# A change to a kernel

A Trainium2 kernel in raw Bass. Each change is traced through the code before it is run; then its result is given, and at the end why.

## The inputs

From the reference program:

~~~python
kernel_name = 'mk_macaron_d2_jaxref_r4_a55e92'
~~~

The reference program's inputs, by name, type and shape:

~~~text
L0_attn_x: float32 [8, 1024, 256]
L0_attn_W_qkv: float32 [256, 768]
L0_attn_W_o: float32 [256, 256]
L0_ffn_W_r: float32 [256, 256]
L0_ffn_W_k: float32 [256, 256]
L0_ffn_W_v: float32 [256, 256]
L0_ffn_mu_r: float32 [256]
L0_ffn_mu_k: float32 [256]
L1_attn_Wq: float32 [256, 256]
L1_attn_Wk: float32 [256, 256]
L1_attn_Wv: float32 [256, 256]
L1_attn_Wo: float32 [256, 256]
L1_ffn_W: float32 [256, 256]
L1_ffn_Wp: float32 [64, 256]
L1_ffn_bp: float32 [64]
L1_ffn_sim: float32 [64, 4]
L1_ffn_temp: float32 [1]
L1_ffn_Wd0: float32 [1, 256]
L1_ffn_Wu0: float32 [256, 1]
L1_ffn_Wd1: float32 [2, 256]
L1_ffn_Wu1: float32 [256, 2]
L1_ffn_Wd2: float32 [4, 256]
L1_ffn_Wu2: float32 [256, 4]
L1_ffn_Wd3: float32 [8, 256]
L1_ffn_Wu3: float32 [256, 8]
~~~

## The kernel

This version passes the check below. Parts that the changes do not touch are left out, as marked.

~~~python
import math
from contextlib import ExitStack
import numpy as np
import concourse.bass as bass
from concourse import mybir
F32 = mybir.dt.float32
F32R = mybir.dt.float32r
I32 = mybir.dt.int32
BF16 = mybir.dt.bfloat16
ALU = mybir.AluOpType
ACT = mybir.ActivationFunctionType
AX = mybir.AxisListType.X
P = 128
B, T, D = 8, 1024, 256
NB = B
H, DK = 16, 16
NT = T // P
KT = D // P
NP2 = NT // 2
CH = 512
NC = T // CH
G = 4
NG = H // G
HP = 32
# ... lines 25 to 34 left out
TERMS = 4
MROW = TERMS * DK
SROWS = MROW + 2
VP = DK + 1
VW = H * VP
NPX = 4
NSLOT = 5
ND = 6
def rope_table():
    inv = (1.0 / np.float32(10000.0) ** (np.arange(0, DK, 2, dtype=np.float32) / np.float32(DK))).astype(np.float32)
# ... lines 45 to 51 stand in the diff
        def sb(name, shape, dt=F32):
            return ctx.enter_context(nc.sbuf_tensor(name, shape, dt))
        def sem(name):
            return ctx.enter_context(nc.semaphore(name))
        wr0, wk0, wv0, wq1, wk1, wv1, wf1 = (
            sb(n, [P, KT, D]) for n in ("wr0", "wk0", "wv0", "wq1", "wk1", "wv1", "wf1"))
        wqkv = sb("wqkv", [P, KT, 3 * D])
        wo0 = sb("wo0", [P, KT, D])
# ... lines 60 to 67 left out
        maskneg = sb("maskneg", [P, CH], BF16)
        mask01 = sb("mask01", [P, P])
        hmask = sb("hmask", [P, H // KT])
        pmask = sb("pmask", [P, 2])
        bdmask = sb("bdmask", [P, H // KT, DK])
# ... lines 73 to 76 left out
        xnT = [sb(f"xnT{c}", [P, KT, PAD + CH])[:] for c in range(NC)]
        stq = [sb(f"stq{i}", [P, 2, T], F32R)[:] for i in range(NSLOT)]
        stk = [sb(f"stk{i}", [P, 2, T], F32R)[:] for i in range(NSLOT)]
        vsm = sb("vsm", [P, NT, VW + DK])
        pexp = sb("pexp", [P, NPX, 2, CH])
        ypv = sb("ypv", [P, NC, CH])
        yst = sb("yst", [P, NC, 4, G * DK])
        yrec = sb("yrec", [P, NC, G, G])
# ... lines 85 to 88 left out
        stats = sb("stats", [P, 2 * NC, 4, 6])
        mv = sb("mv", [P, 2 * NC, 4, 2])
        varep = sb("varep", [P, 2 * NC, 4])
        rstd = sb("rstd", [P, 2 * NC, 4])
        kvar = sb("kvar", [P, 4, H])
        krs = sb("krs", [P, 4, H])
# ... lines 95 to 99 left out
        def ar(at, *shape):
            n = math.prod(shape)
            at = int(at * KB)
            v = arena[:, at:at + n]
            names = "abcd"[:len(shape)]
            return v.rearrange(f"p ({' '.join(names)}) -> p {' '.join(names)}", **dict(zip(names[1:], shape[1:]))) if len(shape) > 1 else v
        qT = ar(0, KT, CH)
        kh = ar(4, 4, D)
        ksq = ar(8, 2, D)
        vlin = ar(10, 4, H // 2, 3 * DK)
        khT = ar(16, KT, CH)
        yT = khT
        qbd = ar(20, 2, KT, 2, P)
        ssb = ar(24, 2, KT, P)
        smask = ar(26, KT, P)
        scm = ar(27, G, CH)
        xmA = ar(35, 2, KT, D)
        kact = xmA
        xmB = ar(39, 2, KT, D)
        th = xmB
        xns = ar(35, 4, D)
        vst = ar(39, 4, H, VP)
        ktmp = ar(43.25, 4, H)
# ... lines 123 to 129 stand in the diff
        rlo = ar(28, 2, CH)
        xnsq = ar(16, 4, D)
        yG = [ar(0, 4, D), ar(4, 4, D)]
        xnsG = yG
        yT1 = [ar(16, KT, CH), ar(20, KT, CH)]
        xnTG = yT1
        xt = ar(27, NC, 4, D)
        raw = ar(0, 8, KT, D)
        rawp = ar(18, D)
        rawd = ar(19, D)
        rawu = ar(20, KT, 4, HP)
        rsim = ar(22, 16, NE)
        rbp = ar(23, P)
        kmean = ar(24, KT, H)
        ones = ar(25, P)
        rawu1 = ar(26, KT, 16)
        bank = [ctx.enter_context(nc.psum_tensor(f"bank{i}", [P, 2 * CH], F32)) for i in range(4)]
        def ps(i, n=1):
            return bank[i // 2][:, (i % 2) * CH:(i % 2) * CH + n * CH]
# ... lines 149 to 152 left out
        w_mem, w_pool, w_norm, w_tm, w_zeroq = sem("w_mem"), sem("w_pool"), sem("w_norm"), sem("w_tm"), sem("w_zeroq")
        w_tr, w_cp, w_cpa, w_rtr = sem("w_tr"), sem("w_cp"), sem("w_cpa"), sem("w_rtr")
# ... lines 155 to 157 left out
        rope_d = nc.inline_tensor(rope_table(), name="rope_table").ap()
        q_d = nc.dram_tensor("q_halves", (NB * 4 * P, T), F32).ap()
        k_d = nc.dram_tensor("k_halves", (NB * 4 * P, T), F32).ap()
        v_d = nc.dram_tensor("v_rows", (NB * T, VW), F32).ap()
        y_d = nc.dram_tensor("y_rows", (NB * T, D), F32).ap()
        x_d = nc.dram_tensor("x_rows", (NB * T, D), F32).ap()
        zero_d = nc.inline_tensor(np.zeros((2, 2 * T), np.float32), name="zero_rows").ap()
        WDVE = ((0, wr0), (1, wk0), (2, wv0), (3, wq1), (4, wk1))
        WACT = ((5, wv1), (6, wf1), (7, wo1))
        with nc.allow_non_contiguous_dma(reason="small weights, once"), nc.Block() as block:
# ... lines 168 to 189 left out
            def _(pool):
# ... lines 191 to 203 left out
                select(maskneg[:, CH - P:CH], ALU.is_ge, MASKED, 0, [[-1, P]], 1).then_inc(w_pool, 1)
                select(mask01[:], ALU.is_ge, 0.0, 0, [[1, P]], -1).then_inc(w_pool, 1)
                select(hmask[:], ALU.is_ge, 0.0, 0, [[-DK, H // KT]], 1).then_inc(w_pool, 1)
# ... lines 207 to 209 left out
                select(hmask[:], ALU.is_ge, 0.0, DK - 1, [[DK, H // KT]], -1).then_inc(w_pool, 1)
# ... lines 211 to 213 left out
                nc.gpsimd.memset(vsm[:, :, VW:VW + DK], 0.0)
                for e in range(NE):
                    nc.gpsimd.memset(first[:, e:e + 1], float(NE - e)).then_inc(w_pool, 1)
                pool.wait_ge(w_pool, 10 + NE)
                for i in range(2):
                    nc.gpsimd.memset(stq[i][MROW:P].bitcast(F32), 0.0).then_inc(w_zeroq, 1)
                    pool.wait_ge(w_zeroq, i + 1)
                pool.wait_ge(w_ssum, 1)
# ... lines 222 to 230 stand in the diff
                    pe.wait_ge(w_raw[m], 16)
                    for k in range(KT):
                        for o in range(KT):
                            last = nc.tensor.transpose(dst[:, k * D + o * P:k * D + (o + 1) * P], raw[:, m, o, k * P:(k + 1) * P],
                                                       ident[:])
                    last.then_inc(w_tr, 1)
                pe.wait_ge(w_pool, 6)
                for m in range(3):
                    turn(m, ps(m))
                pe.wait_ge(w_sq, 1)
                mm(ps(3)[0:PROJ, 0:NE], ones[0:PROJ, 0:PROJ], rsim[0:PROJ, 3], start=True, stop=True).then_inc(w_sum, 1)
                pe.wait_ge(w_rep, 1)
                for k in range(KT):
                    nc.tensor.transpose(ps(7)[:, k * PROJ:(k + 1) * PROJ], rawp[0:PROJ, k * P:(k + 1) * P],
                                        ident[0:PROJ, 0:PROJ])
                    nc.tensor.transpose(ps(7)[:, 128 + 16 * k:144 + 16 * k], rawd[0:16, k * P:(k + 1) * P],
                                        ident[0:16, 0:16])
                    last = nc.tensor.transpose(ps(7)[:, 160 + k * P:160 + (k + 1) * P],
                                               rawu[:, k].rearrange("p j r -> p (j r)"), ident[:])
                last.then_inc(w_rtr, 1)
# ... lines 251 to 265 stand in the diff
                act.dma_start(rawp[0:PROJ], a["L1_ffn_Wp"]).then_inc(w_rt, 16)
                act.dma_start(rsim[0:PROJ, 0], a["L1_ffn_sim"]).then_inc(w_rt, 16)
                act.dma_start(rsim[0:PROJ, 1, 0:1], a["L1_ffn_temp"].partition_broadcast(PROJ)).then_inc(w_rt, 16)
                act.dma_start(rsim[0:PROJ, 2, 0:1], a["L1_ffn_bp"].rearrange("(p o) -> p o", o=1)).then_inc(w_rt, 16)
                act.wait_ge(w_mem, 1)
                r0 = 0
                for e, r in enumerate(RANKS):
                    act.dma_start(rawd[r0:r0 + r], a[f"L1_ffn_Wd{e}"]).then_inc(w_du, 16)
# ... lines 274 to 279 left out
                for m, w in WACT:
                    act.wait_ge(w_tr, m + 1)
                    nc.scalar.copy(w[:].rearrange("p k c -> p (k c)"), ps(m % 7)).then_inc(w_cpa, 1)
            @block.vector
            def _(dve):
                for st in stk[0:3]:
                    nc.vector.memset(st[MROW:P].bitcast(F32), 1.0)
# ... lines 287 to 289 left out
                nc.vector.tensor_tensor(rsim[0:PROJ, 3], rsim[0:PROJ, 0], rsim[0:PROJ, 0], ALU.mult).then_inc(w_sq, 1)
                dve.wait_ge(w_pool, 5)
                nc.vector.tensor_scalar(rbp[0:PROJ, :], ones[0:PROJ, :], rsim[0:PROJ, 2, 0:1], None, ALU.mult).then_inc(w_rbp, 1)
                def place(m, w):
                    dve.wait_ge(w_tr, m + 1)
                    if m in (3, 4):
                        for k in range(KT):
                            last = nc.vector.tensor_copy(w[:, k].rearrange("p (o i h) -> p o i h", o=2, i=DK // 2),
                                                         ps(m)[:, k * D:(k + 1) * D].rearrange("p (h i o) -> p o i h", o=2, i=DK // 2))
                    else:
                        last = nc.vector.tensor_copy(w[:].rearrange("p k c -> p (k c)"), ps(m))
                    last.then_inc(w_cp, 1)
# ... lines 302 to 305 left out
                nc.vector.tensor_copy(rawu[:, :, :, 0:NR], rawu1[:, :, 0:NR].unsqueeze(2).broadcast_to([P, KT, 4, NR])).then_inc(w_rep, 1)
                place(*WDVE[2])
                dve.wait_ge(w_sum, 1)
                nc.vector.tensor_copy(rsim[0:PROJ, 5], ps(3)[0:PROJ, 0:NE]).then_inc(w_ssum, 1)
                dve.wait_ge(w_qkv, 16)
                wk = wqkv[:, :, D:2 * D].rearrange("p k (h d) -> p k h d", h=H)
# ... lines 312 to 314 left out
                nc.vector.tensor_copy(wroute[:, :, 0:PROJ], ps(7)[:, 0:128].rearrange("p (k c) -> p k c", k=KT))
                nc.vector.tensor_copy(wroute[:, :, PROJ:PROJ + NR], ps(7)[:, 128:160].rearrange("p (k c) -> p k c", k=KT)[:, :, 0:NR])
                nc.vector.tensor_copy(wup[:], ps(7)[:, 160:160 + D])
                dve.wait_ge(w_exp, 1)
                dve.wait_ge(w_norm, 2)
                nc.vector.scalar_tensor_tensor(out=rsim[0:PROJ, 6], in0=rsim[0:PROJ, 0], scalar=rsim[0:PROJ, 4, 0:1],
                                               in1=rsim[0:PROJ, 5], op0=ALU.mult, op1=ALU.mult).then_inc(w_sim, 1)
                dve.wait_ge(w_mean, KT)
                for k in range(KT):
                    nc.vector.scalar_tensor_tensor(out=wk[:, k], in0=kmean[:, k].unsqueeze(2).broadcast_to([P, H, DK]),
                                                   scalar=-1.0 / DK, in1=wk[:, k], op0=ALU.mult, op1=ALU.add)
                for m, w in WDVE[3:5]:
                    place(m, w)
                dve.wait_ge(w_pool, 10)
                nc.vector.reduce_sum(pmask[:], hmask[:].rearrange("p (i a) -> p a i", a=2), AX)
# ... lines 330 to 337 stand in the diff
        stream_names = "ln rs xn xu es ep ea".split()
# ... lines 339 to 345 stand in the diff
        for n in chunk_names:
            s[n] = [sem(f"{n}{c}") for c in range(NC)]
        stack_in = [s[f"stack{i}"] for i in range(NSLOT)]
        max_in = [s["mrow0"], s["mrow1"]]
        f_free = [s[f"f_free{i}"] for i in range(3)]
        tunits = [(c, kb, hp) for c in range(NC) for kb in range(4 * (c + 1)) for hp in range(2)]
        NTU = len(tunits)
        packs = (((0, 0), (2, 0)), ((3, 0),), ((1, 0), (5, CH)), ((4, 0),), ((4, CH), (6, CH)), ((5, 0),), ((6, 0),), ((7, 0),),
                 ((7, CH),))
        sunits = []
        for h in range(G):
            for pack in packs:
                col, blocks = 0, []
                for qb, k0 in pack:
                    n = min(P * (qb + 1), k0 + CH) - k0
# ... lines 361 to 384 left out
        for k in range(NU * NB):
            due += USES[k % NU]
            for part in range(min(3, due - n) if k >= FIRST else 0):
                score_at[SX - LEAD + k, part] = divmod(n, NSU)
# ... lines 389 to 396 left out
        sums_at = {SX + NTU * g + (10, NTU + 2)[c]: (g, c) for g in range(NG * NB) for c in range(NC)}
        def width(c, kb):
            return CH - max(0, kb - 4 * c) * P
        def slot(g, hp):
            return (2 * g + hp) % NSLOT
        def loads(g, hp):
            return (2 * g + hp) // NSLOT + 1
        def tokens(dram, b, c):
            return dram[b * T + c * CH:b * T + (c + 1) * CH].rearrange("(t p) c -> p t c", p=P)
# ... lines 406 to 410 left out
        if True:
            with nc.Block() as block:
                ftab = {}
                rtab = {}
                def f_take(*key):
# ... lines 416 to 419 left out
                    return ps(5 + n % 3)
                def f_bank(*key):
                    return ps(5 + ftab[key] % 3)
                def f_filled(eng, *key):
                    eng.wait_ge(s["f_full"], ftab[key] + 1)
                def f_freed(*key):
                    return f_free[ftab[key] % 3]
                def f_gone(eng, *key):
                    eng.wait_ge(f_free[ftab[key] % 3], ftab[key] // 3 + 1)
                def r_take(*key):
# ... lines 430 to 433 left out
                    return ps(3 + n % 2)
                def r_bank(*key):
                    return ps(3 + rtab[key] % 2)
                def r_filled(eng, *key):
                    eng.wait_ge(s["r_full"], rtab[key] + 1)
                def xv(q):
                    return xnT[q][:, :, PAD:PAD + CH] if q < NC else xnTG[q - NC]
                def xq(q):
                    return x[:, 4 * q:4 * q + 4] if q < NC else xt[:, q - NC]
                def weave(core, front, tail, lag=0):
                    live = []
                    for tick in range(NTICK):
                        for b in range(NB):
                            for c in range(NC):
                                if F_AT[b][c] == tick:
                                    live.append((c, front(c, b)))
                                if G_AT[b][c] == tick:
                                    live.append((NC + c, tail(NC + c, b)))
                        live.sort(key=lambda v: v[0])
                        at = CORE_TICKS.get(tick - lag, ())
                        turns = [(step, part) for step in at for part in range(3)]
                        for q in range(-1, 2 * NC):
# ... lines 456 to 458 left out
                            if q < NC:
                                for turn in turns[:1 if q < 0 or len(at) < 2 else 3]:
                                    core(*turn)
                                del turns[:1 if q < 0 or len(at) < 2 else 3]
                def ln_pe(q, b, n, src):
                    yield from idle(3)
                    nc.tensor.wait_ge(s["xn"][q], 4 * norms(q, b, n) + 4)
                    for k in range(KT):
                        bk = f_take(q, b, "xT", n, k)
                        for t in range(4):
                            last = nc.tensor.transpose(bk[:, t * P:(t + 1) * P], src[:, t, k * P:(k + 1) * P], ident[:])
# ... lines 470 to 472 left out
                def norms(q, b, n):
                    return 5 * b + n if q < NC else b
# ... lines 475 to 517 left out
                def lin_pe(c, b):
# ... lines 519 to 541 left out
                    def scores(j, half):
# ... lines 543 to 546 left out
                        for k in range(KT):
                            for i in range(2):
                                rows = slice(HP * (2 * half + i), HP * (2 * half + i + 1))
                                last = mm(bks[i][:, k * D:(k + 1) * D], khT[rows, k, j * P:(j + 1) * P], qbd[rows, j % 2, k],
# ... lines 551 to 553 left out
                    def state(j):
# ... lines 555 to 557 left out
                        bk = f_take(c, b, "st", j)
                        for k in range(KT):
                            last = mm(bk[:, k * P:(k + 1) * P], kh[:, j, k * P:(k + 1) * P],
                                      vlin[:, j, 4 * k:4 * k + 4].rearrange("p q (s d) -> p q s d", d=DK)[:, :, 0:3:2], start=True, stop=True)
                        last.then_inc(s["f_full"], 1)
                    def outputs(j):
                        t = 4 * c + j
                        if t == 1:
                            f_gone(nc.tensor, 0, b, "st", 0)
                        elif t:
                            nc.tensor.wait_ge(s["st"], 6 * b + t - 1)
# ... lines 569 to 578 left out
                        for k in range(KT):
                            for o in range(2):
                                for r in range(G):
                                    at = 3 * DK * (4 * k + r) + DK * o
# ... lines 583 to 586 left out
                    def project(p):
                        for j in (2 * p, 2 * p + 1):
                            f_gone(nc.tensor, c, b, "y", j)
                        bk = f_take(c, b, "lo", p)
# ... lines 591 to 612 left out
                def exp_pe(q, b, n):
                    xn = xv(q)
                    e = 1 if q == 3 else 0
                    yield from ln_pe(q, b, n, xns if q < NC else xnsG[q - NC])
# ... lines 617 to 640 left out
                def qkv_pe(c, b):
# ... lines 642 to 644 left out
                    def heads(w, qk, m):
                        bk = f_take(c, b, "qk", qk, m)
# ... lines 647 to 670 left out
                def tail_pe(q, b):
                    c = q - NC
# ... lines 673 to 694 left out
                def score(g, i):
# ... lines 696 to 699 left out
                    for qb, k0, n, col in blocks:
                        last = mm(bk[:, col:col + n], stq[b_][:, h % 2, qb * P:(qb + 1) * P], stk[b_][:, h % 2, k0:k0 + n],
                                  start=True, stop=True)
                    last.then_inc(s["r_full"], 1)
                def tscore(u):
# ... lines 705 to 710 left out
                    for j in range(2):
                        if u >= 1:
                            nc.tensor.wait_ge(s["exp_done"], 2 * u + j - 1)
                        mm(ps(j)[:, 0:n], stk[b_][:, j, kb * P:(kb + 1) * P],
                                  stq[b_][:, j, (c + 1) * CH - n:(c + 1) * CH], start=True, stop=True).then_inc(
                                      s["t_ps"], 1)
                def values(u):
                    g, i = divmod(u, NTU)
                    c, kb, _ = tunits[i]
                    yu = NC * g + c
# ... lines 721 to 723 left out
                    nc.tensor.wait_ge(s["exp_done"], 2 * u + 2)
                    if i in DIAG:
                        nc.tensor.wait_ge(s["causal"], len(DIAG) * g + DIAG.index(i) + 1)
                    if kb == 0 and yu >= 1:
                        nc.tensor.wait_ge(s["ypv_done"], yu)
                    for j in range(G):
                        at = VP * (G * (g % NG) + j)
                        last = mm(ps(2)[HP * j:HP * (j + 1), CH - n:CH], vsm[:, kb, at:at + HP], pexp[:, (u - 1 + j // 2) % NPX, j % 2, 0:n],
                                  start=kb == 0, stop=kb == 4 * c + 3, tile_position=(0, HP * j))
                    last.then_inc(s["pv_done"], 1)
                def core_pe(t, part):
                    u = t - SX
                    if part == 0 and 0 <= u + 1 < NU * NB:
                        tscore(u + 1)
                    if part == 1 and u % 2 == 0 and 2 <= u < NU * NB + 1:
                        values(u - 1)
                    if (t, part) in score_at:
                        score(*score_at[t, part])
                    if part == 2 and t in y_tr_at:
                        g, c = y_tr_at[t]
                        nc.tensor.wait_ge(s["ypv_done"], NC * g + c + 1)
# ... lines 745 to 748 left out
                    if part == 2 and t in max_tr_at:
                        g = max_tr_at[t]
                        nc.tensor.wait_ge(s["mx_comb"], g + 1)
# ... lines 752 to 756 left out
                def ln_dve(q, b, n, dst, ready):
# ... lines 758 to 768 left out
                    for t in range(4):
                        nc.vector.tensor_scalar(dst[:, t], xs[:, t], mv[:, q, t, 0:1], rstd[:, q, t:t + 1], ALU.subtract,
                                                ALU.mult).then_inc(s["xn"][q], 1)
# ... lines 772 to 776 left out
                def ffn_dve(c, b, f):
                    def ready():
                        if f:
                            for p in range(2):
                                f_gone(nc.vector, c, b, "lo", p)
                        elif b:
# ... lines 783 to 787 left out
                    for m, (xm, name) in enumerate(((xmA, "mixk"), (xmB, "mixr"))):
                        for k in range(KT):
                            nc.vector.wait_ge(s[name][c], 4 * b + 2 * f + k + 1)
                            nc.vector.scalar_tensor_tensor(out=xm[:, :, k], in0=xv(c)[:, k].rearrange("p (h t) -> p h t", h=2),
                                                           scalar=mu[:, m, 0, k:k + 1], in1=xm[:, :, k], op0=ALU.mult,
# ... lines 793 to 795 left out
                    for p in range(2):
# ... lines 797 to 799 left out
                        nc.vector.scalar_tensor_tensor(out=tv, in0=tv, scalar=1.0, in1=f_bank(c, b, "o", f, p), op0=ALU.add,
                                                       op1=ALU.mult).then_inc(f_freed(c, b, "o", f, p), 1)
                        f_gone(nc.vector, c, b, "o", f, p)
                        xs = xq(c)[:, 2 * p:2 * p + 2]
                        nc.vector.scalar_tensor_tensor(out=xs, in0=th[:, p], scalar=0.25, in1=xs, op0=ALU.mult,
                                                       op1=ALU.add).then_inc(s["xu"][c], 1)
                        yield
                def rsqrt(y, v, tmp, done, count):
# ... lines 808 to 814 left out
                    then(nc.vector.tensor_scalar(y.bitcast(I32), tmp.bitcast(I32), -1.0, float(0x5f3759df), ALU.mult, ALU.add))
                    for _ in range(3):
                        then(nc.vector.scalar_tensor_tensor(out=tmp, in0=y, scalar=-0.5, in1=y, op0=ALU.mult, op1=ALU.mult))
                        then(nc.vector.tensor_tensor(tmp, tmp, v, ALU.mult))
                        then(nc.vector.scalar_tensor_tensor(out=y, in0=tmp, scalar=1.5, in1=y, op0=ALU.add, op1=ALU.mult))
                    assert count == end
                NEWTON = 12
                def lin_dve(c, b):
                    yield from ln_dve(c, b, 1, xns, lambda: updated(c, b, 2))
                    yield from idle(4)
                    for j in range(4):
                        nc.vector.wait_ge(s["ksq"][c], 4 * b + j + 1)
                        nc.vector.reduce_sum(kvar[:, j], ksq[:, j % 2].rearrange("p (h d) -> p h d", h=H), AX).then_inc(s["kvar"][c], 1)
# ... lines 828 to 834 left out
                    def masked(j):
                        if c == 0 and j == 0 and b >= 3:
                            for o in range(NC):
                                nc.vector.wait_ge(s["xout"][o], 16 * (b - 2))
                        elif c == 0 and j == 0 and b:
                            nc.vector.wait_ge(s["qkout"][1], 64 * b)
                        for i in range(2):
                            f_filled(nc.vector, c, b, "sc", j, i)
                            nc.vector.tensor_tensor(scm[:, i].rearrange("p (j c) -> p j c", j=G),
                                                    f_bank(c, b, "sc", j, i).rearrange("p (j c) -> p j c", j=G),
                                                    mask01[:].unsqueeze(1).broadcast_to([P, G, P]), ALU.mult).then_inc(
                                                        f_freed(c, b, "sc", j, i), 1)
                    def state(j):
# ... lines 848 to 850 left out
                        f_filled(nc.vector, c, b, "st", j)
                        if t >= 2:
                            nc.vector.wait_ge(s["st"], 6 * b + t - 1)
                        nc.vector.tensor_tensor(smask if t else ssb[:, 0],
                                                f_bank(c, b, "st", j)[:, 0:D].rearrange("p (k c) -> p k c", k=KT),
                                                bdmask[:].rearrange("p h d -> p (h d)").unsqueeze(1).broadcast_to([P, KT, P]),
                                                ALU.mult).then_inc(f_freed(c, b, "st", j), 1)
                    def added(p):
                        f_filled(nc.vector, c, b, "lo", p)
                        xs = xq(c)[:, 2 * p:2 * p + 2]
                        nc.vector.tensor_tensor(xs, xs, f_bank(c, b, "lo", p).rearrange("p (t c) -> p t c", t=2), ALU.add).then_inc(
                            f_freed(c, b, "lo", p), 1)
# ... lines 863 to 873 left out
                def exp_dve(q, b, n, ready):
# ... lines 875 to 886 left out
                    def over(v):
                        return v.unsqueeze(2).broadcast_to([P, 4, NE])
                    yield from ln_dve(q, b, n, xns if q < NC else xnsG[q - NC], ready)
# ... lines 890 to 892 left out
                    then(nc.vector.tensor_tensor(projb[e], rt[:, :, 0:PROJ], bpb[:].unsqueeze(1).broadcast_to([P, 4, PROJ]), ALU.add), False)
                    then(nc.vector.tensor_tensor(row(0), rt[:, :, PROJ + NR:RW], bsb[:].unsqueeze(1).broadcast_to([P, 4, NE]), ALU.add),
                         False)
                    nc.vector.tensor_copy(dg[:, e, :, 0:NR], rt[:, :, PROJ:PROJ + NR]).then_inc(f_freed(q, b, "rt"), 1)
# ... lines 897 to 903 left out
                    then(nc.vector.tensor_tensor(row(0), row(0), over(one(1)), ALU.mult))
# ... lines 905 to 908 left out
                    then(nc.vector.tensor_tensor(row(2), row(2), first[:].unsqueeze(1).broadcast_to([P, 4, NE]), ALU.mult))
# ... lines 910 to 915 left out
                    then(nc.vector.tensor_tensor(row(5), row(3), over(one(5)), ALU.mult))
                    f_gone(nc.vector, q, b, "rt")
                    r0 = 0
                    for k, r in enumerate(RANKS):
                        dv = dg[:, e, :, r0:r0 + r]
                        then(nc.vector.tensor_tensor(dv, dv, row(5)[:, :, k:k + 1].broadcast_to([P, 4, r]), ALU.mult), False)
# ... lines 922 to 924 left out
                    for p in range(2):
                        f_filled(nc.vector, q, b, "up", p)
                        xs = xq(q)[:, 2 * p:2 * p + 2]
                        nc.vector.scalar_tensor_tensor(out=xs, in0=f_bank(q, b, "up", p).rearrange("p (t c) -> p t c", t=2), scalar=0.5,
                                                       in1=xs, op0=ALU.mult, op1=ALU.add).then_inc(f_freed(q, b, "up", p), 1)
                        yield
                def both(eng, q, b, stage):
                    for p in range(2):
                        f_gone(eng, q, b, stage, p)
# ... lines 934 to 947 stand in the diff
                            nc.vector.wait_ge(s["qkout"][c], 64 * b + 32)
                        elif c:
                            nc.vector.wait_ge(s["qkout"][0], 64 * b + 64)
                        nc.vector.tensor_tensor(rlo.bitcast(F32R), ra, rhi, ALU.subtract).then_inc(s["rlo"][c], 1)
                    yield
                    rope(0, 0)
                    yield
# ... lines 955 to 974 left out
                def tail_dve(q, b):
                    c = q - NC
                    yield from idle(7)
                    for p in range(2):
# ... lines 979 to 981 left out
                        nc.vector.tensor_tensor(xs, xs, f_bank(q, b, "so", p).rearrange("p (t c) -> p t c", t=2), ALU.add).then_inc(
                            f_freed(q, b, "so", p), 1)
                        yield
                    yield from exp_dve(q, b, 0, lambda: both(nc.vector, q, b, "so"))
                    yield
                def negate(g):
# ... lines 988 to 991 left out
                    nc.vector.tensor_scalar(mhi[:, g % 2], mt, -1.0, None, ALU.mult).then_inc(s["m_hl"], 1)
                    nc.vector.wait_ge(s["m_hl"], g + 1)
                    nc.vector.scalar_tensor_tensor(out=mlo[:, g % 2], in0=mt, scalar=-1.0, in1=mhi[:, g % 2].bitcast(F32),
                                                   op0=ALU.mult, op1=ALU.subtract).then_inc(s["r_used"], 1)
                def finish(g, c):
                    yu = NC * g + c
                    yt = r_bank("y", g, c).rearrange("p (b j r) -> p b j r", b=4, j=G)
                    r_filled(nc.vector, "y", g, c)
                    nc.vector.reciprocal(yrec[:, c], yt[:, :, :, DK]).then_inc(s["y_rec"], 1)
                    nc.vector.wait_ge(s["y_rec"], yu + 1)
                    if g:
                        nc.vector.wait_ge(s["y_out"][c], 16 * g)
                    nc.vector.tensor_tensor(yst[:, c].rearrange("p b (j d) -> p b j d", j=G), yt[:, :, :, 0:DK],
                                            yrec[:, c].unsqueeze(3).broadcast_to([P, 4, G, DK]), ALU.mult).then_inc(s["r_used"], 1)
                def core_dve(t, part):
                    if (t, part) in score_at:
                        g, i = score_at[t, part]
                        h, blocks = sunits[i]
                        r_filled(nc.vector, "s", g, i)
                        for qb, k0, n, col in blocks:
                            dst = mxa[:, g % 2, NT * h + qb:NT * h + qb + 1] if k0 == 0 else mxb[:, g % 2, 4 * h + qb - 4:4 * h + qb - 3]
                            sc = r_bank("s", g, i)[:, col:col + n]
                            if k0 + n == P * (qb + 1):
                                last = nc.vector.tensor_tensor_reduce(out=sc, in0=sc, in1=maskneg[:, CH - n:CH], scale=1.0, scalar=LOWEST,
# ... lines 1016 to 1019 left out
                        if i == NSU - 1:
                            nc.vector.wait_ge(s["r_used"], rtab["s", g, i] + 1)
                            late = mxa[:, g % 2].rearrange("p (h q) -> p h q", h=G)[:, :, NT // 2:NT]
                            nc.vector.tensor_tensor(late, late, mxb[:, g % 2].rearrange("p (h q) -> p h q", h=G), ALU.max).then_inc(
                                s["mx_comb"], 1)
                    if part == 2 and t in y_tr_at:
                        finish(*y_tr_at[t])
                    if part == 2 and t in max_tr_at:
# ... lines 1028 to 1031 left out
                def ln_act(q, b, n):
                    yield from idle(4)
                    for k in range(KT):
                        f_filled(nc.scalar, q, b, "xT", n, k)
                        nc.scalar.copy(xv(q)[:, k], f_bank(q, b, "xT", n, k)).then_inc(f_freed(q, b, "xT", n, k), 1)
                    yield
                def ffn_act(c, b, f):
                    yield from ln_act(c, b, 2 * f)
                    xT_ready(nc.scalar, c, b, 2 * f)
                    if c == 0:
# ... lines 1042 to 1044 left out
                        nc.scalar.copy(xnT[1][:, :, PAD - 1:PAD], xnT[0][:, :, PAD + CH - 1:PAD + CH]).then_inc(s["carry"], 1)
                    else:
                        nc.scalar.wait_ge(s["carry"], 2 * b + f + 1)
                    for k in range(KT):
                        nc.scalar.activation(xmA[:, :, k], xnT[c][:, k, PAD - 1:PAD - 1 + CH].rearrange("p (h t) -> p h t", h=2),
# ... lines 1050 to 1052 left out
                    def relu(h):
                        f_filled(nc.scalar, c, b, "k", f, h)
                        nc.scalar.activation(kact[:, h].rearrange("p m t -> p (m t)"), f_bank(c, b, "k", f, h),
                                             ACT.Relu).then_inc(f_freed(c, b, "k", f, h), 1)
# ... lines 1057 to 1060 left out
                    def gate(p):
                        f_filled(nc.scalar, c, b, "r", f, p)
                        nc.scalar.activation(th[:, p].rearrange("p t c -> p (t c)"), f_bank(c, b, "r", f, p), ACT.Tanh,
                                             scale=0.5).then_inc(f_freed(c, b, "r", f, p), 1)
# ... lines 1065 to 1076 left out
                def lin_act(c, b):
                    yield from ln_act(c, b, 1)
                    yield
                    for m in range(KT):
# ... lines 1081 to 1083 left out
                        nc.scalar.copy(qT[:, m], f_bank(c, b, "q", m)).then_inc(f_freed(c, b, "q", m), 1)
                        yield
                    for j in range(4):
                        if j >= 2:
                            nc.scalar.wait_ge(s["kvar"][c], 4 * b + j - 1)
                        elif c:
# ... lines 1090 to 1094 left out
                        nc.scalar.activation(ksq[:, j % 2], bk[:, 0:D], ACT.Square, scale=DK ** -0.5).then_inc(s["ksq"][c], 1)
                        nc.scalar.copy(kh[:, j], bk[:, 0:D])
                        nc.scalar.copy(vlin[:, j].rearrange("p q (s d) -> p q s d", d=DK)[:, :, 0:3:2],
                                       bk[:, D:2 * D].rearrange("p (q s d) -> p q s d", s=2, d=DK)).then_inc(f_freed(c, b, "kv", j), 1)
                        yield
                    for k in range(KT):
                        f_filled(nc.scalar, c, b, "khT", k)
                        nc.scalar.copy(khT[:, k], f_bank(c, b, "khT", k)).then_inc(f_freed(c, b, "khT", k), 1)
                        yield
                    def raw(j):
                        if c == 0 and j == 0 and b >= 3:
                            for o in range(NC):
                                nc.scalar.wait_ge(s["xout"][o], 16 * (b - 2))
                        elif c == 0 and j == 0 and b:
                            nc.scalar.wait_ge(s["qkout"][1], 64 * b)
                        for i in (2, 3):
                            f_filled(nc.scalar, c, b, "sc", j, i)
                            nc.scalar.copy(scm[:, i], f_bank(c, b, "sc", j, i)).then_inc(f_freed(c, b, "sc", j, i), 1)
                    def heads_out(j):
                        f_filled(nc.scalar, c, b, "y", j)
                        nc.scalar.copy(yT[:, :, j * P:(j + 1) * P],
                                       f_bank(c, b, "y", j)[:, 0:D].rearrange("p (k c) -> p k c", k=KT)).then_inc(f_freed(c, b, "y", j), 1)
# ... lines 1117 to 1128 left out
                def exp_act(q, b, n):
# ... lines 1130 to 1143 left out
                    last.then_inc(f_freed(q, b, "dgT"), 1)
                    yield
                    yield from idle(3)
                def qkv_act(c, b):
                    yield from ln_act(c, b, 4)
                    yield from idle(3)
                    def rows(p):
# ... lines 1151 to 1155 left out
                        nc.scalar.copy(vst[:, 2 * p:2 * p + 2, :, 0:DK],
                                       f_bank(c, b, "v1", p).rearrange("p (t h d) -> p t h d", t=2, h=H)).then_inc(f_freed(c, b, "v1", p), 1)
                    def high(qk):
                        nc.scalar.wait_ge(s["rr"][c], 2 * b + qk + 1)
                        if qk:
                            nc.scalar.wait_ge(s["qkout"][c], 64 * b + 32)
                        elif c:
                            nc.scalar.wait_ge(s["qkout"][0], 64 * b + 64)
                        nc.scalar.copy(rhi.bitcast(F32R), ra).then_inc(s["rhi"][c], 1)
                    rows(0)
                    yield
                    rows(1)
# ... lines 1168 to 1179 left out
                def tail_act(q, b):
                    c = q - NC
                    yield from idle(5)
                    for k in range(KT):
                        f_filled(nc.scalar, q, b, "yT", k)
                        nc.scalar.copy(yT1[c][:, k], f_bank(q, b, "yT", k)).then_inc(f_freed(q, b, "yT", k), 1)
# ... lines 1186 to 1189 left out
                def core_act(t, part):
                    u = t - SX
                    if part == 0 and 0 <= u < NU * NB:
# ... lines 1193 to 1195 left out
                        if u >= NPX:
                            nc.scalar.wait_ge(s["pv_done"], (u - NPX) // 2 + 1)
                        for j in range(2):
                            nc.scalar.wait_ge(s["t_ps"], 2 * u + j + 1)
                            nc.scalar.activation(pexp[:, u % NPX, j, 0:n], ps(j)[:, 0:n], ACT.Exp, scale=DK ** -0.5).then_inc(s["exp_done"], 1)
                    if part == 0 and t in sums_at:
                        g, c = sums_at[t]
                        nc.scalar.wait_ge(s["pv_done"], (NTU * g + (8 if c == 0 else NTU)) // 2)
                        if g:
                            nc.scalar.wait_ge(s["r_full"], rtab["y", g - 1, c] + 1)
                        nc.scalar.copy(ypv[:, c], ps(2)).then_inc(s["ypv_done"], 1)
# ... lines 1207 to 1217 left out
                def ffn_pool(c, b, f):
# ... lines 1219 to 1224 left out
                    for k in range(KT):
                        nc.gpsimd.tensor_scalar(xmB[:, :, k], xnT[c][:, k, PAD - 1:PAD - 1 + CH].rearrange("p (h t) -> p h t", h=2),
                                                mu[:, 1, 1, k:k + 1], zcol[:], ALU.mult, ALU.add).then_inc(s["mixr"][c], 1)
                    yield
                    yield from idle(8)
                def lin_pool(c, b):
                    yield from ln_pool(c, b, 1)
                    if c == 0:
                        nc.gpsimd.memset(vlin[:, :, :, DK:2 * DK], 0.0).then_inc(s["lz"], 1)
                    yield from idle(7)
                    def spread_heads(j):
# ... lines 1236 to 1242 left out
                        for o in range(2):
                            nc.gpsimd.tensor_scalar(qbd[:, j % 2, :, o], qT[:, :, j * P:(j + 1) * P], pmask[:, o:o + 1], zcol[:],
                                                    ALU.mult, ALU.add).then_inc(s["qbd"][c], 1)
                    def scaled(j):
# ... lines 1247 to 1249 left out
                        v = vlin[:, j].rearrange("p q (s d) -> p q s d", d=DK)[:, :, 0:3:2]
                        nc.gpsimd.tensor_tensor(v, v, krs[:, j].rearrange("p (q s) -> p q s", s=2).unsqueeze(3).broadcast_to([P, H // 2, 2, DK]),
                                                ALU.mult).then_inc(s["vs"][c], 1)
# ... lines 1253 to 1258 left out
                    def state(j):
# ... lines 1260 to 1262 left out
                        f_gone(nc.gpsimd, c, b, "st", j)
                        if t >= 2:
                            nc.gpsimd.wait_ge(s["st"], 6 * b + t - 1)
                            f_filled(nc.gpsimd, (t - 1) // 4, b, "y", (t - 1) % 4)
                        else:
                            f_gone(nc.gpsimd, 0, b, "st", 0)
                        nc.gpsimd.tensor_tensor(ssb[:, t % 2], ssb[:, (t - 1) % 2], smask, ALU.add).then_inc(s["st"], 1)
# ... lines 1270 to 1295 left out
                def qkv_pool(c, b):
                    yield from ln_pool(c, b, 4)
                    yield
                    if c == 0:
                        nc.gpsimd.wait_ge(s["xu"][1], 4 * b + 4)
                        nc.gpsimd.memset(vst[:, :, :, DK:VP], 1.0).then_inc(s["vone"][0], 1)
                    yield
                    yield
                    def add(qk):
                        nc.gpsimd.wait_ge(s["rab"][c], 4 * b + 2 * qk + 2)
                        for m in range(KT):
                            f_gone(nc.gpsimd, c, b, "qk", qk, m)
                        nc.gpsimd.tensor_tensor(ra, ra, rb, ALU.add).then_inc(s["rr"][c], 1)
# ... lines 1309 to 1313 left out
                    yield from idle(2)
                def front_pool(c, b):
                    yield from ffn_pool(c, b, 0)
                    yield from lin_pool(c, b)
                    yield from ffn_pool(c, b, 1)
                    yield from exp_pool(c, b, 3)
                    yield from qkv_pool(c, b)
                def tail_pool(q, b):
# ... lines 1322 to 1328 stand in the diff
                        v = pexp[:, u % NPX, :, 0:P]
                        nc.gpsimd.affine_select(out=v, in_=v, compare_op=ALU.is_ge, fill=0.0, base=0, pattern=[[0, 2], [1, P]],
                                                channel_multiplier=-1).then_inc(s["causal"], 1)
                @block.gpsimd
                def _(pool):
                    weave(core_pool, front_pool, tail_pool)
                def batch_rows(dram, b):
                    return dram[b * 4 * P:(b + 1) * 4 * P]
                def stack_load(g, hp):
                    b, h = g // NG, G * (g % NG) + 2 * hp
                    b_ = slot(g, hp)
                    nc.sync.dma_start(stq[b_][MROW:SROWS].bitcast(F32).rearrange("p h t -> p (h t)"), zero_d).then_inc(stack_in[b_], 16)
                    qr, kr = (batch_rows(d, b).rearrange("(x h) t -> x (h t)", h=H)[:, T * h:T * (h + 2)] for d in (q_d, k_d))
                    for st, r, src in ((stq[b_], 0, qr[0:2 * DK]), (stk[b_], 0, kr[0:2 * DK]), (stq[b_], 2, qr[0:2 * DK]),
                                       (stk[b_], 2, kr[DK:2 * DK]), (stk[b_], 3, kr[0:DK])):
                        nc.sync.dma_start(st[DK * r:DK * r + src.shape[0]].bitcast(F32).rearrange("p h t -> p (h t)"), src).then_inc(
                            stack_in[b_], 16)
                load_at = {}
                for n in range(2 * NG * NB):
                    at = SX - LEAD + n * NTU // 2 - 4
                    if n >= NSLOT:
                        at = max(at, SX + NTU * ((n - NSLOT) // 2 + 1))
                    load_at.setdefault(at, []).append(divmod(n, 2))
                def core_sp(t, part):
                    sp = nc.sync
                    if part:
                        return
                    if t - 1 in max_tr_at:
                        g = max_tr_at[t - 1]
                        sp.wait_ge(s["r_used"], rtab["m", g] + 1)
                        for hp in range(2):
                            for i, m in enumerate((mhi, mlo)):
                                sp.dma_start(stq[slot(g, hp)][MROW + i:MROW + i + 1].bitcast(F32).rearrange("o h t -> o (h t)"),
                                             m[2 * NT * hp:2 * NT * (hp + 1), g % 2].bitcast(F32)).then_inc(max_in[g % 2], 16)
                    if t - 1 in y_tr_at:
# ... lines 1364 to 1366 left out
                        sp.dma_start(tokens(y_d, b, c)[:, :, DK * h:DK * (h + G)], yst[:, c]).then_inc(s["y_out"][c], 16)
                    for g, hp in load_at.get(t, ()):
                        n = 2 * g + hp
                        b = g // NG
                        for o in range(NC):
                            sp.wait_ge(s["qkout"][o], 64 * b + 64)
                        if n >= NSLOT:
# ... lines 1374 to 1379 stand in the diff
                            if t == at:
                                for o in range(NC):
                                    sp.wait_ge(s["vout"][o], 16 * b + 16)
                                if b:
                                    sp.wait_ge(s["pv_done"], (NU * b - (8, 0)[k]) // 2)
                                sp.dma_start(vsm[:, 4 * k:4 * k + 4, 0:VW], tokens(v_d, b, k)).then_inc(s["v_in"], 16)
                def front_sp(c, b):
                    sp = nc.sync
                    yield from idle(52)
                    if c == 0:
# ... lines 1390 to 1397 stand in the diff
                    both(sp, c, b, "up")
                    sp.dma_start(tokens(x_d, b, c), x[:, 4 * c:4 * c + 4]).then_inc(s["xsave"][c], 16)
                    yield from idle(3)
                    if b + 1 < NB:
                        sp.wait_ge(s["xn"][c], 20 * b + 20)
                        sp.wait_ge(s["xsave"][c], 16 * b + 16)
                        sp.dma_start(x[:, 4 * c:4 * c + 4], tokens(x_all, b + 1, c)).then_inc(s["xin"][c], 16)
                    yield from idle(6)
                    def halves(dram, qk):
                        cs = slice(c * CH, (c + 1) * CH)
                        v = batch_rows(dram, b).rearrange("(s o r) t -> s r o t", s=2, o=2)
                        sp.wait_ge(s["rhi"][c], 2 * b + qk + 1)
                        sp.dma_start(v[0][:, :, cs], rhi).then_inc(s["qkout"][c], 16)
                        sp.wait_ge(s["rlo"][c], 2 * b + qk + 1)
                        sp.dma_start(v[1][:, :, cs], rlo).then_inc(s["qkout"][c], 16)
                    halves(q_d, 0)
                    both(sp, c, b, "v1")
# ... lines 1415 to 1418 left out
                def tail_sp(q, b):
                    c = q - NC
                    sp = nc.sync
                    for o in range(NC):
                        sp.wait_ge(s["qkout"][o], 64 * min(b + 3, NB))
                    sp.wait_ge(s["y_out"][c], 16 * NG * (b + 1))
                    if b:
                        for o in range(NC):
# ... lines 1427 to 1433 left out
                    both(sp, q, b, "up")
# ... lines 1435 to 1437 left out
                def _(sp):
                    weave(core_sp, front_sp, tail_sp)
                    for c in range(NC):
# ... lines 1441 to 1444 left out
def kernel(**inputs):
# ... lines 1446 to 1449 left out
    for name in _INS:
        arr = np.ascontiguousarray(inputs[name])
        arrays[f"in_{name}"] = arr
        aps[name] = nc.dram_tensor(f"in_{name}", arr.shape, mybir.dt.from_np(arr.dtype), kind="ExternalInput").ap()
    out = nc.dram_tensor("out_0", (B, T, D), F32, kind="ExternalOutput").ap()
# ... lines 1455 to 1457 left out
~~~

## The check

Each version is built for the chip and then run in the instruction-level simulator with its race detector on. The run must end, and the outputs must be finite and agree with the reference within bounds. A version can fail by a data race, a semaphore race, a deadlock, NaN or inf, wrong values, a read of memory that it has not written, or a refusal by the build. The simulator fills memory that was never written with NaN and refuses most reads of bytes that still belong to an earlier tile. The race detector takes semaphore waits and drains, with what follows from them, as order. Queue order serves between TensorE's matmuls and transposes, except in the row-tile case below; on another engine it does not order a compute instruction's write after an earlier compute instruction's read, whatever the distance. It also counts as data races, when nothing orders them, two engines on one PSUM bank and 32-partition quadrant, reads included; two matmuls from different row tiles of one tiling mode into one bank and quadrant; and two Pool instructions in which different Q7 cores both read or both write the same 16 partitions, the cores being counted from each operand's start partition. A wait on an engine's compute instruction covers its earlier compute instructions. Most reads of SBUF or PSUM bytes last written under another tensor's name are refused, padding included.

## Change 1, to the kernel above

~~~diff
--- before.py
+++ after.py
@@ -45,7 +45,8 @@
     freqs = np.outer(np.arange(T, dtype=np.float32), inv).astype(np.float32)
     emb = np.concatenate([freqs, freqs], -1)
     cos, sin = np.cos(emb), np.sin(emb)
-    return np.stack([cos[:, 0::2].T, cos[:, 1::2].T, -sin[:, 0::2].T, sin[:, 1::2].T], axis=1).astype(np.float32)
+    table = np.stack([cos[:, 0::2].T, cos[:, 1::2].T, -sin[:, 0::2].T, sin[:, 1::2].T], axis=1).astype(np.float32)
+    return np.ascontiguousarray(table.reshape(DK // 2, 4, NC, CH).transpose(0, 2, 1, 3))
 def macaron(nc, a, out):
     ctx = ExitStack()
     with ctx:
@@ -123,7 +124,7 @@
         projb = [ar(43.5, 4, PROJ), ar(24, 4, PROJ)]
         psq = [ar(44.5, 4, PROJ), ar(25, 4, PROJ)]
         dgT = [ar(44.5, 4, P), ar(25, 4, P)]
-        ropet = ar(0, 4, T)
+        ropet = ar(0, NC, 4, CH)
         ra = ar(16, 2, CH)
         rb = ar(20, 2, CH)
         rhi = ar(24, 2, CH)
@@ -222,9 +223,6 @@
                 nc.gpsimd.tensor_scalar(rsim[0:PROJ, 5], rsim[0:PROJ, 5], 1e-24, None, ALU.max).then_inc(w_norm, 1)
                 pool.wait_ge(w_norm, 1)
                 nc.gpsimd.tensor_tensor(rsim[0:PROJ, 5], rsim[0:PROJ, 5], mhalf[0:PROJ, 0:NE], ALU.pow).then_inc(w_norm, 1)
-                for i in range(2, NSLOT):
-                    nc.gpsimd.memset(stq[i][MROW:P].bitcast(F32), 0.0).then_inc(w_zeroq, 1)
-                    pool.wait_ge(w_zeroq, i + 1)
             @block.tensor
             def _(pe):
                 def turn(m, dst):
@@ -251,15 +249,15 @@
                 pe.wait_ge(w_ssum, 1)
                 for m in range(3, 5):
                     turn(m, ps(m))
+                for m in range(5, 7):
+                    turn(m, ps(m))
+                pe.wait_ge(w_cp, 1)
+                turn(7, ps(0))
                 pe.wait_ge(w_sim, 1)
                 pe.wait_ge(w_rbp, 1)
                 for k in range(KT):
                     mm(ps(7)[:, 424 + 8 * k:424 + 8 * k + NE], rawp[0:PROJ, k * P:(k + 1) * P], rsim[0:PROJ, 6], start=True, stop=True)
                 mm(ps(7)[:, 448:448 + NE], rbp[0:PROJ, :], rsim[0:PROJ, 6], start=True, stop=True).then_inc(w_ps2, 1)
-                for m in range(5, 7):
-                    turn(m, ps(m))
-                pe.wait_ge(w_cp, 1)
-                turn(7, ps(0))
                 pe.wait_ge(w_wo0, 16)
             @block.scalar
             def _(act):
@@ -330,8 +328,6 @@
                 nc.vector.tensor_copy(bdmask[:], hmask[:].unsqueeze(2).broadcast_to([P, H // KT, DK]))
                 dve.wait_ge(w_mu, 48)
                 nc.vector.tensor_scalar(mu[:, :, 1, :], mu[:, :, 0, :], -1.0, 1.0, ALU.mult, ALU.add)
-                for st in stk[3:]:
-                    nc.vector.memset(st[MROW:P].bitcast(F32), 1.0)
                 dve.wait_ge(w_ps2, 1)
                 nc.vector.tensor_copy(wroute[:, :, PROJ + NR:RW], ps(7)[:, 424:440].rearrange("p (k c) -> p k c", k=KT)[:, :, 0:NE])
                 nc.vector.tensor_copy(bsb[:], ps(7)[:, 448:448 + NE])
@@ -339,7 +335,7 @@
         chunk_names = ("mixk mixr mix kact ksq kvar newton qbd vs sel rab rr rhi rlo qkout vone vout xsave xin gy gx xout "
                        "y_out").split()
         plain_names = ("carry st lz f_full f_free0 f_free1 f_free2 stack0 stack1 stack2 stack3 stack4 mrow0 mrow1 v_in r_full r_used "
-                       "mx_comb m_hl t_ps exp_done causal pv_done ypv_done y_rec rope_in").split()
+                       "mx_comb m_hl t_ps exp_done causal pv_done ypv_done y_rec rope_in0 rope_in1 rows").split()
         s = {n: sem(n) for n in plain_names}
         for n in stream_names:
             s[n] = [sem(f"{n}{q}") for q in range(2 * NC)]
@@ -934,14 +930,14 @@
                 def qkv_dve(c, b):
                     def ready():
                         both(nc.vector, c, b, "up")
-                        nc.vector.wait_ge(s["rope_in"], 16 * b + 16)
+                        both(nc.vector, 1, b, "lo")
                     yield from ln_dve(c, b, 4, xnsq, ready)
                     def rope(qk, m):
                         f_filled(nc.vector, c, b, "qk", qk, m)
                         src = f_bank(c, b, "qk", qk, m)
-                        cs = slice(c * CH, (c + 1) * CH)
-                        nc.vector.tensor_tensor(ra[:, m], src, ropet[:, m, cs], ALU.mult).then_inc(s["rab"][c], 1)
-                        nc.vector.tensor_tensor(rb[:, 1 - m], src, ropet[:, 3 - m, cs], ALU.mult).then_inc(f_freed(c, b, "qk", qk, m), 1)
+                        nc.vector.wait_ge(s[f"rope_in{c}"], 16 * b + 16)
+                        nc.vector.tensor_tensor(ra[:, m], src, ropet[:, c, m], ALU.mult).then_inc(s["rab"][c], 1)
+                        nc.vector.tensor_tensor(rb[:, 1 - m], src, ropet[:, c, 3 - m], ALU.mult).then_inc(f_freed(c, b, "qk", qk, m), 1)
                     def low(qk):
                         nc.vector.wait_ge(s["rhi"][c], 2 * b + qk + 1)
                         if qk:
@@ -1322,7 +1318,12 @@
                     yield from idle(9)
                     yield from exp_pool(q, b, 0)
                     yield
+                ROWS = [(stq[i], 0.0) for i in range(2, NSLOT)] + [(stk[i], 1.0) for i in range(3, NSLOT)]
                 def core_pool(t, part):
+                    if part == 0 and t >= 20 and t % 5 == 0 and t // 5 - 4 < len(ROWS):
+                        i = t // 5 - 4
+                        st, v = ROWS[i]
+                        nc.gpsimd.memset(st.bitcast(F32), v).then_inc(s["rows"], 1)
                     u = t - SX - 1
                     if part == 0 and 0 <= u < NU * NB and u % NTU in DIAG:
                         nc.gpsimd.wait_ge(s["exp_done"], 2 * u + 2)
@@ -1374,6 +1375,8 @@
                             old = (n - NSLOT) // 2
                             sp.wait_ge(s["t_ps"], 2 * NTU * (old + 1))
                             sp.wait_ge(max_in[old % 2], 64 * (old // 2 + 1))
+                        elif n == 0:
+                            sp.wait_ge(s["rows"], len(ROWS))
                         stack_load(g, hp)
                     for b in range(NB):
                         for k, at in enumerate((SX + NU * b - 7, SX + NU * b + 3)):
@@ -1390,8 +1393,10 @@
                         yield from idle(18)
                         for p in range(2):
                             f_gone(sp, 1, b, "lo", p)
-                        sp.dma_start(ropet[:].rearrange("p a t -> p (a t)"),
-                                     rope_d.rearrange("i a t -> i (a t)").unsqueeze(1).broadcast_to([DK // 2, H, 4 * T])).then_inc(s["rope_in"], 16)
+                        for o in range(NC):
+                            sp.dma_start(ropet[:, o].rearrange("p a t -> p (a t)"),
+                                         rope_d[:, o].rearrange("i a t -> i (a t)").unsqueeze(1).broadcast_to([DK // 2, H, 4 * CH])).then_inc(
+                                s[f"rope_in{o}"], 16)
                         yield from idle(7)
                     else:
                         yield from idle(25)
~~~

### Trace

1. The hunks, in order.
 - `rope_table` now returns an array of shape (8, NC, 4, CH) instead of (8, 4, T).
 - `ropet` becomes `ar(0, NC, 4, CH)`.
 - The Pool preamble loses the memsets of `stq[2..4][MROW:P]` and their `w_zeroq` increments 3 to 5.
 - The PE preamble moves `turn(5)`, `turn(6)`, the `w_cp` wait and `turn(7, ps(0))` ahead of the `w_sim`/`w_rbp` waits.
 - The DVE preamble loses the memsets of `stk[3:]`.
 - `rope_in` becomes `rope_in0` and `rope_in1`; `rows` is new.
 - `qkv_dve` waits for chunk 1's "lo" in `ready`, and for `rope_in{c}` in `rope`.
 - `core_pool` gains five memsets at t = 20, 25, 30, 35, 40.
 - The SP load n = 0 waits for `rows`.
 - The rope DMA becomes two DMAs.

2. Table and indices. `np.stack(..., axis=1)` gives (8, 4, 1024). The reshape gives (8, 4, 2, 512), and the transpose (0, 2, 1, 3) gives (8, 2, 4, 512). So element [i, c, a, t] is the old [i, a, 512c + t], and `ropet[:, c, m]` equals the old `ropet[:, m, cs]`. The same holds for 3 - m. `qT = ar(0, KT, CH)` followed by `kh` at 4 shows that one arena unit is 256 floats. `ropet` holds 4096 floats both before and after, so it still covers 0 to 16.

3. Rope DMAs. The destination `ropet[:, o]` is [128, 4, 512], contiguous within the row, and merges to [128, 2048]. The source `rope_d[:, o]` is [8, 4, 512], merges to [8, 2048] and is broadcast to [8, 16, 2048]. Both have 128 x 2048 elements, with partition 16i + h reading row i as before. Each DMA adds 16 to its own semaphore, once per batch. That agrees with a wait of 16b + 16: 16 at b = 0, 64 at b = 3, 128 at b = 7. With two separate semaphores, neither DMA can stand in for the other.

4. Does dropping the rope wait from `ready` expose the xnsq write? `xnsq = ar(16, 4, D)` lies over `khT`/`yT` at 16 to 20. The old order came through SP, which waited `f_gone(sp, 1, b, "lo", p)` before its DMA. Now DVE waits the same condition itself through `both(nc.vector, 1, b, "lo")`. The frees come from `added(p)`, which first does `f_filled(..., "lo", p)`, so PE's read of `yT` is complete. PE's `project` also waited for "y" to be freed, so ACT's `yT` writes are covered. For c = 0 this is the case that matters; for c = 1 it is already met.

5. Could that wait be a self-deadlock, since DVE itself does `added`? The old rope wait could pass only after SP saw those same frees. So DVE must already have issued chunk 1's `added` before chunk 0's `ready`. The requirement is unchanged and no cycle is added.

6. The later writers ra (16), rb (20), rhi (24) and rlo (28). `rope` waits `rope_in{c}` before its first multiply, so `ropet[:, c]` is read only after it has landed. Pool's `add` waits `rab`, ACT's `high` waits `rr`, and `low` waits `rhi`; all of these follow from `rope`. PE's reads of `xnsq` precede the qk matmuls, and `f_filled` for "qk" orders the ra write after them.

7. The reuse of 0 to 16 by the next batch. Half 1 (8 to 16) is now read only in chunk 1's rope and half 0 only in chunk 0's. The old chunk 1 touched part of all four quarters, so the order that protected the old reads likely protects these too. Each half's DMA is known complete before its reads, through DVE's own wait. The lines inside `ln_pool` and the early `lin_act` waits are left out.

8. PE preamble. `w_tr` still rises in the order m = 0..7, so ACT's waits of 6, 7 and 8 match banks `ps(5)`, `ps(6)` and `ps(7 % 7 = 0)`. Printed preamble uses of PSUM before this are `ps(0..2)`, `ps(3)` for the sum, `ps(7)`, and then `ps(3)`, `ps(4)`. So 5 and 6 are fresh. `ps(0)` is guarded by `w_cp >= 1`, the first `place`; the lines with places 0 and 1 are left out, and the wait is the same as before the move.

9. Does an early `turn(7)` collide with DVE or stall it? DVE's reads of the transposes in `ps(7)` come before its `w_sim` increment, and PE's matmuls into `ps(7)` still wait `w_sim`. ACT reads banks 5, 6 and 0 while PE writes 7, which are different banks. `raw` has a separate plane for each m, so turns 5 to 7 need only `w_raw[m]`. Nothing printed makes those loads depend on `w_sim` or `w_ps2`. No cycle shows.

10. Stack rows. Slots `stq[0]` and `stq[1]` keep their preamble memsets, and DVE still covers `stk[0:3]`. ROWS holds `stq[2], stq[3], stq[4]` with 0.0 and `stk[3], stk[4]` with 1.0, so all ten tiles are covered. At t = 20 the index is 0, at 30 it is 2, at 40 it is 4, and at 45 it is 5, which is excluded. `rows` ends at 5 = `len(ROWS)`. The operand is SBUF, viewed as fp32 as before, and legal for Pool.

11. The new memsets cover all 128 partitions, where the old ones began at 64. Could they wipe loaded rows 0 to 63? SP waits `rows >= 5` before load n = 0, and all later loads are issued later by SP, so every DMA follows every memset. `load_at` is nondecreasing in n, so n = 0 is first. DMAs fill rows 0:32 and 32:64 of `stq`, and 0:32, 32:48 and 48:64 of `stk`. Rows 64 and 65 of `stq` are zeroed and later hold the maxima. Rows from 66 keep 0, and `stk`'s rows from 64 keep 1. PE waits on the stack semaphore of a DMA issued after the `rows` wait, so the memset is ordered before its read.

12. Do the Q7 cores overlap? Each memset starts at partition 0 and goes to its own tile. The removed ones were on tiles 2 to 4 only, so no tile gets two Pool memsets. The Trainium skill's warning about consecutive Pool instructions concerns one reading what another core wrote, and nothing on Pool reads these tiles.

13. Can SP hang at `rows`? Before it, SP waits `qkout >= 64` on both chunks, so batch 0's front, Pool's part included, is through. `core_pool`'s own waits begin at u >= 0, that is t >= SX + 1. The values of SX and CORE_TICKS are left out. A hang would need steps 20 to 40 to be missing or to lie behind SX. The front's `idle(52)`, `idle(18)` and further idles before `qkout` suggest that SX is well beyond 40. `w_zeroq` could have a wait of 5 in a left-out line; the printed waits on it are Pool's own, and those for 3 to 5 went with their memsets.

14. Semaphore count: 28 plain + 7 x 4 + 23 x 2 = 102, plus a few dozen `w_` ones. That is well under the 256 the Trainium skill gives per NeuronCore.

15. Weighing. No printed line yields a fault. The riskiest new access is the whole-tile Pool memset against the stack loads, closed by `sp.wait_ge(s["rows"], len(ROWS))`. Next is the xnsq write, closed by `both(nc.vector, 1, b, "lo")`. Residual doubt lies in the left-out step schedule and any hidden `w_zeroq` wait. The forecast is a pass.

Verdict before the run: it passes the check (chance of passing: 86 in 100).

### Result

The version passed the check. It also gave the right result on a Trainium2 chip.

## Why change 1 passed

A near version failed with a data race:

~~~text
RaceCondition: Serialization hazard (Pool instruction with Q7 core 4 writing SBUF partitions 64-79 then Pool instruction with Q7 core 0 writing SBUF partitions 64-79): the earlier instruction is Pool instruction #40 and engine Pool is only synchronized with Pool instructions through #38 when the current instruction issues; two Q7 cores both reading, or both writing, the same 16 SBUF partitions at the same time can corrupt data and hang the Pool engine (seen on trn2 hardware). Make the Pool engine wait for the earlier instruction's completion before it issues the current one.
Earlier instruction:
[cut]
~~~

From that version to this one:

~~~diff
--- before.py
+++ after.py
@@ -1324,6 +1324,5 @@
                         i = t // 5 - 4
                         st, v = ROWS[i]
-                        nc.gpsimd.memset(st[MROW:P].bitcast(F32), v).then_inc(s["rows"], 1)
-                        nc.gpsimd.wait_ge(s["rows"], i + 1)
+                        nc.gpsimd.memset(st.bitcast(F32), v).then_inc(s["rows"], 1)
                     u = t - SX - 1
                     if part == 0 and 0 <= u < NU * NB and u % NTU in DIAG:
~~~

The place that could most easily break is the Pool memset in `core_pool`, issued among the other Pool work. The rule, from the message: two Pool instructions in which different Q7 cores write the same 16 partitions need a completion wait between them. The tile does not matter, and cores are counted from the operand's start partition.

The near version wrote `st[MROW:P]`, which starts at partition 64, so its core 0 writes 64-79. A Pool instruction starting at partition 0 writes 64-79 with core 4, which is the pair in the message. The second is this memset: the two versions differ only in its lines, and the race is gone in the passing one. The first, #40, is cut off. The wait on `rows` stood after the memset, so it came too late for the Pool instruction before it: Pool was synchronized only through #38.

The passing line, `nc.gpsimd.memset(st.bitcast(F32), v)`, starts at 0. Core k then writes the same 16 partitions as in the other printed Pool work in this block, such as that on `vlin`, `ssb`, `vst` and `pexp`, so no wait is needed before or after it. Filling rows 0 to 63 as well is harmless, since the stack loads overwrite them later.

In the kernel before the change, `stq[i][MROW:P]` was safe in the preamble: `pool.wait_ge(w_pool, 10 + NE)` came before the first, and each was followed by its own `w_zeroq` wait. The `rsim[0:PROJ]` instructions between the second and the third write only partitions below 64, since two blocks of PROJ columns fill `ps(7)[:, 0:128]`.

The trace in hindsight. The forecast was right. Step 12 decided the case but gave only half the reason. "Each memset starts at partition 0" is the deciding fact, while the step closed on tiles and on Pool reading them. The hazard is also between two writes, across different tiles, against neighbouring Pool work that the step did not examine. Step 15 named the stack loads as the riskiest access; those are ordered by the `rows` wait.

Steps 7, 8 and 13 rested partly on left-out lines. The pass settles their doubts for the simulator: the five memsets are reached, no hidden `w_zeroq` wait hangs, and the reuse of the rope area raises no race.

To carry over. When a Pool instruction is moved among other Pool work, compare its start partition with its neighbours': if different Q7 cores both read or both write the same 16 partitions, even in different tiles, a wait or an explicit drain that covers the earlier instruction is needed before the later one issues, and a wait after the moved instruction comes too late for the one before it.
